# A change to a kernel

A Trainium2 kernel in Tile for eight cores. Each change is traced through the code before it is run; then its result is given, and at the end why.

## The inputs

From the reference program:

~~~python
kernel_name = 'mk_seq_preln_d1_jaxref_r8_f16ede'
~~~

The reference program's inputs, by name, type and shape, before any split over the cores:

~~~text
L0_attn_x: bfloat16 [8, 256, 256]
L0_attn_Wq: bfloat16 [256, 256]
L0_attn_bq: bfloat16 [256]
L0_attn_Wk: bfloat16 [256, 256]
L0_attn_bk: bfloat16 [256]
L0_attn_Wv: bfloat16 [256, 256]
L0_attn_bv: bfloat16 [256]
L0_attn_Wo: bfloat16 [256, 256]
L0_attn_bo: bfloat16 [256]
L0_ffn_router_w: bfloat16 [256, 8]
L0_ffn_w1: bfloat16 [8, 256, 1024]
L0_ffn_w2: bfloat16 [8, 512, 256]
L0_ffn_w_gate: bfloat16 [256, 1024]
L0_ffn_w_up: bfloat16 [256, 1024]
L0_ffn_w_down: bfloat16 [1024, 256]
~~~

## The kernel

This version passes the check below.

~~~python
import concourse.bass as bass
import concourse.tile as tile
from concourse import mybir
from concourse.dve_ops import TENSOR_MUL_SAT
from concourse.kernels.custom_comms.operand import get_peer_info
from concourse.libnrt import ArmIdentity
from concourse.masks import make_identity
AF = mybir.ActivationFunctionType
ALU = mybir.AluOpType
ET = mybir.EngineType
BF = mybir.dt.bfloat16
F16 = mybir.dt.float16
F32 = mybir.dt.float32
I32 = mybir.dt.int32
U32 = mybir.dt.uint32
GROUPS = [list(range(8))]
BIG = 3.0e38
def input_shard_spec():
    return {"L0_attn_x": (("core_a", "core_b", "hbm"), None, None)}
def kernel(tc: tile.TileContext, ins: dict, outs: list) -> None:
    nc = tc.nc
    out = outs[0]
    by_logical = {a.logical: a.pa for a in (ArmIdentity(k, n=128) for k in range(128))}
    x_d = ins["L0_attn_x"]
    with tc.sbuf_pool(name="w", bufs=1) as wp, tc.sbuf_pool(name="a", bufs=1) as ap, tc.sbuf_pool(
        name="t", bufs=3
    ) as tp, tc.psum_pool(name="ps", bufs=1) as ps, tc.manual_schedule(
        engines={ET.PE, ET.Activation, ET.DVE, ET.SP, ET.Pool}
    ):
        xt = ap.tile([128, 2, 256], BF, name="xt")
        wraw = {n: wp.tile([128, 2, 256], BF, name=f"wr_{n}") for n in "kvqo"}
        ball = ap.tile([128, 4, 256], BF, name="ball")
        nc.vector.memset(ball[:].bitcast(F32), 0.0)
        brow = {n: ball[:, i, :] for i, n in enumerate("kqvo")}
        wr = ap.tile([128, 2, 8], BF, name="wr")
        def load_w(n):
            nc.sync.dma_start(out=wraw[n][:], in_=ins[f"L0_attn_W{n}"][:, :].rearrange("(j p) d -> p j d", p=128))
        def load_b(n, eng):
            eng.dma_start(out=brow[n][0:1], in_=ins[f"L0_attn_b{n}"][:].unsqueeze(0))
        def load_k(name, src, nk):
            t = wp.tile([128, nk, src.shape[-1]], BF, name=name)
            nc.sync.dma_start(out=t[:], in_=src.rearrange("(k p) e -> p k e", p=128))
            return t
        nc.sync.dma_start(out=xt[:], in_=x_d[0].rearrange("(j p) d -> p j d", p=128))
        load_w("k")
        load_w("v")
        load_w("q")
        wg = load_k("wg", ins["L0_ffn_w_gate"][:, :], 2)
        load_b("q", nc.sync)
        load_w("o")
        load_b("o", nc.sync)
        nc.sync.dma_start(out=wr[:], in_=ins["L0_ffn_router_w"][:, :].rearrange("(k p) e -> p k e", p=128))
        wu = load_k("wu", ins["L0_ffn_w_up"][:, :], 2)
        w1, w2 = [], []
        for e in range(8):
            if e == 6:
                wd = load_k("wd", ins["L0_ffn_w_down"][:, :], 8)
            w1.append(load_k(f"w1_{e}", ins["L0_ffn_w1"][e], 2))
            w2.append(load_k(f"w2_{e}", ins["L0_ffn_w2"][e], 4))
        zb = ap.tile([128, 512], BF, name="zb")
        nc.vector.memset(zb[:].bitcast(F32), 0.0)
        onesb = ap.tile([128, 256], BF, name="onesb")
        nc.vector.memset(onesb[:], 1.0)
        m1 = ap.tile([128, 1], F32, name="m1")
        nc.vector.memset(m1[:], -1.0)
        eps = ap.tile([128, 1], F32, name="eps")
        nc.vector.memset(eps[:], 1e-5)
        nc.scalar.preload_act_table_set("natural_log_exp_and_others")
        nc.vector.memset(ball[32:33, 0:2, :], 1.0)
        for n in "kv":
            load_b(n, nc.gpsimd)
        ident = ap.tile([128, 128], BF, name="ident")
        make_identity(nc, ident[:])
        uinc = ap.tile([128, 256], BF, name="uinc")
        nc.gpsimd.affine_select(uinc[:], onesb[:], pattern=[[1, 256]], compare_op=ALU.is_ge, fill=0.0, base=0, channel_multiplier=-1)
        ustr = ap.tile([128, 128], BF, name="ustr")
        nc.gpsimd.affine_select(ustr[:], onesb[:, 0:128], pattern=[[1, 128]], compare_op=ALU.is_gt, fill=0.0, base=0, channel_multiplier=-1)
        turn = {"g": 0, "u": 0}
        def bank(where, shape=(128, 2, 256), dt=F32):
            if where in turn:
                turn[where] += 1
                where = (0 if where == "g" else 2) + (turn[where] + 1) % 2
            return ps.tile(list(shape), dt, name=f"b{where}")
        def clear(t, n=1):
            for _ in range(n):
                nc.tensor.matmul(t[:].rearrange("p a b -> p (a b)"), lhsT=zb[:, 0:128], rhs=zb[:], start=True, stop=True)
        y5 = bank(5)
        clear(y5, 4)
        wT = {}
        wps = {}
        def transpose_w(n, where):
            wps[n] = bank(where, dt=BF)
            for et in range(2):
                for k in range(2):
                    nc.tensor.transpose(wps[n][:, k, et * 128:(et + 1) * 128], wraw[n][:, et, k * 128:(k + 1) * 128], ident[:])
            wT[n] = wp.tile([128, 2, 256], BF, name=f"wT_{n}")
        def stats(src, tag):
            st = tp.tile([128, 6], F32, name=f"st{tag}")
            nc.vector.bn_stats(st[:], src)
            mv = tp.tile([128, 2], F32, name=f"mv{tag}")
            nc.vector.bn_aggr(mv[:], st[:])
            rs = tp.tile([128, 1], F32, name=f"rs{tag}")
            ln = tp.tile([128, 1], F32, name=f"ln{tag}")
            nc.scalar.activation(ln[:], mv[:, 1:2], AF.Ln, bias=eps[:])
            nc.scalar.activation(rs[:], ln[:], AF.Exp, scale=-0.5)
            return mv, rs
        def norm(dst, src, mv, rs):
            nc.vector.tensor_scalar(dst, src, mv[:, 0:1], rs[:], ALU.subtract, ALU.mult)
        def tok(j):
            return slice(j * 128, (j + 1) * 128)
        def transpose_tok(src, j, where):
            p_ = bank(where, (128, 2, 128), BF)
            for k in range(2):
                nc.tensor.transpose(p_[:, k, :], src[:, j, k * 128:(k + 1) * 128], ident[:])
            return p_
        xn = ap.tile([128, 2, 256], BF, name="xn")
        xnT = ap.tile([128, 2, 256], BF, name="xnT")
        transpose_w("k", 0)
        clear(y5, 1)
        transpose_w("v", 2)
        mr = [stats(xt[:, j, :], "1") for j in range(2)]
        for j in range(2):
            norm(xn[:, j, :], xt[:, j, :], *mr[j])
        xp = [transpose_tok(xn, 0, 7), transpose_tok(xn, 1, 3)]
        nc.scalar.activation(wT["k"][:], wps["k"][:], AF.Copy)
        nc.vector.tensor_copy(xnT[:, :, tok(0)], xp[0][:])
        nc.vector.tensor_copy(xnT[:, :, tok(1)], xp[1][:])
        nc.scalar.activation(wT["v"][:], wps["v"][:], AF.Copy)
        transpose_w("q", 1)
        nc.vector.tensor_copy(wT["q"][:], wps["q"][:])
        f32t = lambda name: ap.tile([128, 2, 256], F32, name=name)
        ek, eq, phk, phq = f32t("ek"), f32t("eq"), f32t("phk"), f32t("phq")
        kv = ap.tile([128, 2, 256], BF, name="kv")
        def proj_tok(n, j, where):
            p_ = bank(where, (128, 256))
            for k in range(2):
                nc.tensor.matmul(p_[:], lhsT=xnT[:, k, tok(j)], rhs=wT[n][:, k, :], start=(k == 0), stop=False)
            nc.tensor.matmul(p_[:], lhsT=onesb[:, 0:128], rhs=brow[n], start=False, stop=True)
            return p_
        pk = [proj_tok("k", 0, 6)]
        pv = [proj_tok("v", 0, 4)]
        pk.append(proj_tok("k", 1, 0))
        pv.append(proj_tok("v", 1, 2))
        nc.scalar.activation(ek[:, 0, :], pk[0][:], AF.Exp, bias=m1[:])
        nc.scalar.activation(ek[:, 1, :], pk[1][:], AF.Exp, bias=m1[:])
        pq = []
        for et, where in enumerate((7, 1)):
            p_ = bank(where, (128, 256))
            for k in range(2):
                nc.tensor.matmul(p_[:], lhsT=wT["q"][:, k, tok(et)], rhs=xnT[:, k, :], start=(k == 0), stop=False)
            nc.tensor.matmul(p_[:], lhsT=brow["q"][:, tok(et)], rhs=onesb[:], start=False, stop=True)
            pq.append(p_)
        for i in range(2):
            nc.scalar.activation(eq[:, i, :], pq[i][:], AF.Exp, bias=m1[:])
        for j in range(2):
            nc.vector.scalar_tensor_tensor(phk[:, j, :], ek[:, j, :], 1.0, pk[j][:], ALU.min, ALU.max)
        for j in range(2):
            nc.vector.tensor_tensor(kv[:, j, :], phk[:, j, :], pv[j][:], ALU.mult)
        for et in range(2):
            nc.vector.scalar_tensor_tensor(phq[:, et, :], eq[:, et, :], 1.0, pq[et][:], ALU.min, ALU.max)
        transpose_w("o", 3)
        nc.scalar.activation(wT["o"][:], wps["o"][:], AF.Copy, scale=0.25)
        ctx = ap.tile([128, 2, 256], BF, name="ctx")
        pcs = [bank(6, (128, 256)), bank(4, (128, 256))]
        for et in range(2):
            nc.tensor.matmul(pcs[et][:], lhsT=kv[:, 0, tok(et)], rhs=uinc[:], start=True, stop=False)
            nc.tensor.matmul(pcs[et][:, 128:256], lhsT=kv[:, 1, tok(et)], rhs=uinc[:, 0:128], start=False, stop=True)
            nc.vector.tensor_tensor(ctx[:, et, :], phq[:, et, :], pcs[et][:], ALU.mult)
        x1 = ap.tile([128, 2, 256], F32, name="x1")
        px1 = [bank(0, (128, 256)), bank(2, (128, 256))]
        for j in range(2):
            nc.tensor.matmul(px1[j][:], lhsT=onesb[:, 0:128], rhs=brow["o"], start=True, stop=False)
            nc.tensor.matmul(px1[j][:], lhsT=ident[:], rhs=xt[:, j, :], start=False, stop=False)
        h = ap.tile([128, 2, 256], BF, name="h")
        hT = ap.tile([128, 2, 256], BF, name="hT")
        mr = []
        for j in range(2):
            for k in range(2):
                nc.tensor.matmul(px1[j][:], lhsT=ctx[:, k, tok(j)], rhs=wT["o"][:, k, :], start=False, stop=(k == 1))
            mr.append(stats(px1[j][:], "2"))
        for j in range(2):
            norm(h[:, j, :], px1[j][:], *mr[j])
        nc.scalar.preload_act_table_set("silu_and_others")
        clear(y5, 7)
        y4 = bank(4)
        clear(y4, 1)
        ytiles = [y4, y5]
        xp = [transpose_tok(h, 0, 7), transpose_tok(h, 1, 3)]
        for j in range(2):
            nc.vector.tensor_copy(hT[:, :, tok(j)], xp[j][:])
        for j in range(2):
            nc.scalar.activation(x1[:, j, :], px1[j][:], AF.Copy)
        iota8 = ap.tile([128, 2, 2, 8], F32, name="iota8")
        nc.gpsimd.iota(iota8[:], pattern=[[0, 4], [1, 8]], base=0, channel_multiplier=0, allow_small_or_imprecise_dtypes=True)
        iota = ap.tile([128, 512], F16, name="iota")
        nc.gpsimd.iota(iota[:], pattern=[[1, 512]], base=0, channel_multiplier=0, allow_small_or_imprecise_dtypes=True)
        iotam = ap.tile([128, 256], F16, name="iotam")
        nc.gpsimd.iota(iotam[:], pattern=[[1, 256]], base=-1024, channel_multiplier=0, allow_small_or_imprecise_dtypes=True)
        um = ap.tile([128, 128], BF, name="um")
        umt = ap.tile([128, 128], BF, name="umt")
        nc.gpsimd.tensor_scalar(umt[:], ident[:], -1024.0, None, ALU.mult)
        nc.gpsimd.tensor_tensor(um[:], umt[:], ustr[:], ALU.add)
        every = [ap.tile([128, 8, 256], BF, name=f"every{j}") for j in range(2)]
        pl = bank(7, (128, 2, 8))
        for j in range(2):
            for k in range(2):
                nc.tensor.matmul(pl[:, j, :], lhsT=hT[:, k, j * 128:(j + 1) * 128], rhs=wr[:, k, :], start=(k == 0), stop=(k == 1))
        mx = ap.tile([128, 2, 8], F32, name="mx")
        ix = ap.tile([128, 2, 8], U32, name="ix")
        for j in range(2):
            nc.vector.max(mx[:, j, :], pl[:, j, :])
        for j in range(2):
            nc.vector.max_index(ix[:, j, :], mx[:, j, :], pl[:, j, :])
        oh = ap.tile([128, 2, 2, 8], F32, name="oh")
        gt = ap.tile([128, 2, 2, 8], F32, name="gt")
        ixb = ix[:, :, 0:2].rearrange("p j c -> p c j").unsqueeze(3).broadcast_to([128, 2, 2, 8])
        nc.vector.tensor_tensor(oh[:], iota8[:], ixb, ALU.is_equal)
        nc.vector.tensor_tensor(gt[:], iota8[:], ixb, ALU.is_gt)
        mg = ap.tile([128, 2, 2, 8], BF, name="mg")
        nc.vector.tensor_tensor(mg[:, :, 0, :], oh[:, 0], oh[:, 1], ALU.add)
        nc.vector.tensor_tensor(mg[:, :, 1, :], gt[:, 0], gt[:, 1], ALU.add)
        dl = ap.tile([128, 2], F32, name="dl")
        nc.vector.tensor_tensor(dl[:], mx[:, :, 0], mx[:, :, 1], ALU.subtract)
        th = ap.tile([128, 2], F32, name="th")
        nc.scalar.activation(th[:], dl[:], AF.Tanh, scale=0.5)
        acts = ap.tile([128, 8, 256], BF, name="acts")
        glu_pending = []
        def glu_mm(m):
            g = bank("g")
            u = bank("u")
            for dst, w in ((g, wg), (u, wu)):
                for i in range(2):
                    for k in range(2):
                        c = (m + i) * 128
                        nc.tensor.matmul(dst[:, i, :], lhsT=w[:, k, c:c + 128], rhs=hT[:, k, :], start=(k == 0), stop=(k == 1))
            sg = tp.tile([128, 2, 256], BF, name="sg")
            nc.scalar.activation(sg[:], g[:], AF.Silu)
            glu_pending.append((m, sg, u))
        def glu_mul():
            m, sg, u = glu_pending.pop(0)
            nc.vector.tensor_tensor(acts[:, m:m + 2, :], sg[:], u[:], ALU.mult)
        glu_mm(0)
        pp = bank(7, (128, 2, 2, 8))
        pc = bank(6, (1, 2, 8))
        for j in range(2):
            nc.tensor.matmul(pc[:].rearrange("p a b -> p (a b)"), lhsT=onesb[:, 0:1], rhs=mg[:, j].rearrange("p a b -> p (a b)"), start=(j == 0), stop=(j == 1))
        first = True
        for c in range(2):
            for j in range(2):
                mms = [(um if c == 0 else ustr, mg[:, j, 0, :])]
                if j:
                    mms.append((onesb, mg[:, 0, 0, :]))
                if c:
                    mms += [(onesb, mg[:, 0, 1, :]), (onesb, mg[:, 1, 1, :])]
                for w, r in mms:
                    nc.tensor.matmul(pp[:, c, j, :], lhsT=w[:, 0:128], rhs=r, start=first, stop=False, skip_group_check=True)
                    first = False
        tab = ap.tile([1, 2, 8], I32, name="tab")
        nc.vector.tensor_scalar(tab[:, 0, :], pc[:, 0, :], 1.0, None, ALU.max)
        nc.vector.tensor_copy(tab[:, 1, :], pc[:, 1, :])
        pos = ap.tile([128, 2, 2, 8], F32, name="pos")
        nc.vector.tensor_copy(pos[:], pp[:])
        def load(row, eng, lo, hi):
            return nc.values_load_multi_w_load_instructions(
                tab[0:1, row, :], [eng], min_val=lo, max_val=hi,
                skip_runtime_bounds_check_because="counts and offsets of 512 sorted pairs")[1]
        P = ap.tile([128, 8, 2, 256], BF, name="P")
        def make_p(e):
            eng = nc.vector if e < 4 else nc.gpsimd
            for j in range(2):
                eng.tensor_scalar(P[:, e, j, :], iotam[:], pos[:, 0, j, e:e + 1], None, ALU.is_equal)
        make_p(0)
        glu_mul()
        glu_mm(2)
        make_p(1)
        glu_mul()
        glu_mm(4)
        make_p(2)
        glu_mul()
        for e in range(4, 6):
            make_p(e)
        cval, sh, sa, sd = {}, [], [], []
        npe = load(0, ET.PE, 1, 256)
        nac = load(0, ET.Activation, 1, 256)
        ndv = load(0, ET.DVE, 1, 256)
        oac = load(1, ET.Activation, 0, 512)
        odv = load(1, ET.DVE, 0, 512)
        for regs, eng, n, pat in ((sh, nc.tensor, npe, lambda v: [(1, v)]), (sa, nc.scalar, nac, lambda v: [(1, v), (256, 2)]),
                                  (sd, nc.vector, ndv, lambda v: [(256, 2), (1, v)])):
            regs += [eng.shape_register(e) for e in range(8)]
            for e in range(0, 8, 4):
                eng.move_shape(regs[e:e + 4], [pat(n[i]) for i in range(e, e + 4)])
        xe, acte = [None] * 8, [None] * 8
        yb = [ap.tile([128, 768], BF, name=f"yb{k}") for k in range(2)]
        def gather(e):
            px = bank(7)
            for k in range(2):
                for j in range(2):
                    nc.tensor.matmul(px[:, k, :].shape_from_register(sh[e]), lhsT=h[:, j, k * 128:(k + 1) * 128],
                                     rhs=P[:, e, j, :].shape_from_register(sh[e]), start=(j == 0), stop=(j == 1))
            xe[e] = tp.tile([128, 2, 256], BF, name="xe")
            nc.scalar.activation(xe[e][:].shape_from_register(sa[e]), px[:].shape_from_register(sa[e]), AF.Copy)
        def expert_in(e):
            act = acte[e] = tp.tile([128, 4, 256], BF, name="acte")
            for m in range(0, 4, 2):
                g = bank("g")
                u = bank("u")
                for dst, c0 in ((g, 0), (u, 512)):
                    for i in range(2):
                        for k in range(2):
                            c = c0 + (m + i) * 128
                            nc.tensor.matmul(
                                dst[:, i, :].shape_from_register(sh[e]), lhsT=w1[e][:, k, c:c + 128],
                                rhs=xe[e][:, k, :].shape_from_register(sh[e]), start=(k == 0), stop=(k == 1))
                sg = tp.tile([128, 2, 256], BF, name="sg")
                nc.scalar.activation(sg[:].shape_from_register(sa[e]), g[:].shape_from_register(sa[e]), AF.Silu)
                av, uv, sv = (t.rearrange("p i n -> p n i").shape_from_register(sd[e]) for t in (act[:, m:m + 2, :], u[:], sg[:]))
                nc.vector.custom_op(TENSOR_MUL_SAT, out=av, in0=uv, in1=sv, s0=BIG, s1=-BIG)
        def expert_out(e):
            y = ytiles[e % 2]
            for k in range(2):
                for m in range(4):
                    nc.tensor.matmul(y[:, k, :].shape_from_register(sh[e]), lhsT=w2[e][:, m, k * 128:(k + 1) * 128],
                                     rhs=acte[e][:, m, :].shape_from_register(sh[e]), start=(m == 0), stop=(m == 3))
            nc.scalar.activation(yb[0][:, bass.ds(oac[e], 256)], y[:, 0, :], AF.Copy)
            nc.vector.tensor_copy(yb[1][:, bass.ds(odv[e], 256)], y[:, 1, :])
        gather(0)
        glu_mm(6)
        glu_mul()
        make_p(3)
        gather(1)
        expert_in(0)
        slot = ap.tile([128, 2, 2], F32, name="slot")
        sl = ap.tile([128, 2, 2, 8], F32, name="sl")
        for c in range(2):
            nc.vector.tensor_tensor(sl[:, c], oh[:, c], pos[:, 1], ALU.mult)
        nc.vector.tensor_reduce(slot[:], sl[:], mybir.AxisListType.X, ALU.add)
        s12 = ap.tile([128, 2, 2], F32, name="s12")
        nc.vector.tensor_scalar(s12[:, 0, :], th[:], 0.5, 0.5, ALU.mult, ALU.add)
        nc.vector.tensor_scalar(s12[:, 1, :], th[:], -0.5, 0.5, ALU.mult, ALU.add)
        Pw = ap.tile([128, 2, 512], BF, name="Pw")
        pw = [[ap.tile([128, 512], BF, name=f"pw{j}{c}") for c in range(2)] for j in range(2)]
        def make_pw(j):
            for c in range(2):
                nc.vector.tensor_scalar(pw[j][c][:], iota[:], slot[:, c, j:j + 1], s12[:, c, j:j + 1], ALU.is_equal, ALU.mult)
            nc.gpsimd.tensor_tensor(Pw[:, j, :], pw[j][0][:], pw[j][1][:], ALU.add)
        ST = ap.tile([128, 4, 256], BF, name="ST")
        pf = None
        def down(j):
            for m in range(8):
                nc.tensor.matmul(pf[j][:], lhsT=acts[:, m, tok(j)], rhs=wd[:, m, :], start=(m == 0), stop=False, skip_group_check=True)
        ys = [ap.tile([128, 2, 256], BF, name=f"ys{i}") for i in range(2)]
        def y_rows(i, where, eng):
            p_ = bank(where, dt=BF)
            for s in range(2):
                for k in range(2):
                    nc.tensor.transpose(p_[:, s, k * 128:(k + 1) * 128], yb[k][:, (2 * i + s) * 128:(2 * i + s + 1) * 128], ident[:])
            eng(ys[i][:], p_[:])
        def scatter(i, j):
            for s in range(2):
                nc.tensor.matmul(pf[j][:], lhsT=ST[:, 2 * i + s, tok(j)], rhs=ys[i][:, s, :], start=False, stop=(i == 1 and s == 1), skip_group_check=True)
        for e in range(7):
            if e == 1:
                for j in range(2):
                    make_pw(j)
                for i in range(6, 8):
                    make_p(i)
            if e < 6:
                gather(e + 2)
            expert_in(e + 1)
            expert_out(e)
            if e == 3:
                pst = bank(6, (128, 4, 256), BF)
                for s in range(4):
                    for j in range(2):
                        nc.tensor.transpose(pst[:, s, tok(j)], Pw[:, j, s * 128:(s + 1) * 128], ident[:])
                nc.scalar.activation(ST[:, 0:2, :], pst[:, 0:2, :], AF.Copy)
                nc.vector.tensor_copy(ST[:, 2:4, :], pst[:, 2:4, :])
        pf = [bank(6, (128, 256)), bank(7, (128, 256))]
        down(0)
        y_rows(0, 0, nc.vector.tensor_copy)
        expert_out(7)
        for j in range(2):
            if j:
                down(1)
            scatter(0, j)
        y_rows(1, 2, nc.vector.tensor_copy)
        mine = [ap.tile([128, 256], BF, name=f"mine{j}") for j in range(2)]
        for j in range(2):
            scatter(1, j)
            nc.vector.tensor_tensor(mine[j][:], pf[j][:], x1[:, j, :], ALU.add)
        with tc.collective(replica_groups=GROUPS, shared_outs=[t[:] for t in every], sems=2) as cc:
            for arm in tc.SwitchCoreId([ET.Pool, ET.SP], n=128):
                r = arm.logical % 8
                root = by_logical[arm.logical - r]
                if r == 0:
                    cc.wait_entry_barrier(synchronizes=[])
                    peers = [by_logical[arm.logical + i] for i in range(1, 8)]
                    total = sum(bin(get_peer_info(p, root).peer_dma_mask).count("1") for p in peers)
                    for j in range(2):
                        cc.wait_inc(cc.sems[j], total, acquire=[every[j][:]])
                    for j in range(2):
                        o = out[:, tok(j), :].rearrange("r p d -> p r d")
                        nc.sync.dma_start(out=o[:, 0, :], in_=mine[j][:])
                        nc.sync.dma_start(out=o[:, 1:8, :], in_=every[j][:, 1:8, :])
                else:
                    to = get_peer_info(arm.pa, root)
                    for j in range(2):
                        cc.remote_dma(every[j][:, r, :], mine[j][:], remote_sem=cc.sems[j], pid=to.peer_pid,
                                      routing_id=to.peer_routing_id, dma_engine_mask=to.peer_dma_mask)
~~~

## The check

Each version is built for the chip and then run in the instruction-level simulator with its race detector on. The run must end, and the outputs must be finite and agree with the reference within bounds. A version can fail by a data race, a semaphore race, a deadlock, NaN or inf, wrong values, a read of memory that it has not written, or a refusal by the build. The simulator fills memory that was never written with NaN and refuses most reads of bytes that still belong to an earlier tile. Tile gives a tile its slot at its first write; tiles of one tag take their slots in the order in which the code first writes them, while other ready work may be reordered; a deadlock over slots is found when the kernel is built.

## Change 1, to the kernel above

~~~diff
--- before.py
+++ after.py
@@ -51,12 +51,13 @@
         load_b("o", nc.sync)
         nc.sync.dma_start(out=wr[:], in_=ins["L0_ffn_router_w"][:, :].rearrange("(k p) e -> p k e", p=128))
         wu = load_k("wu", ins["L0_ffn_w_up"][:, :], 2)
-        w1, w2 = [], []
+        w1, w2, wd = [], [], []
         for e in range(8):
-            if e == 6:
-                wd = load_k("wd", ins["L0_ffn_w_down"][:, :], 8)
+            if e == 7:
+                wd.append(load_k("wd0", ins["L0_ffn_w_down"][0:512, :], 4))
             w1.append(load_k(f"w1_{e}", ins["L0_ffn_w1"][e], 2))
             w2.append(load_k(f"w2_{e}", ins["L0_ffn_w2"][e], 4))
+        wd.append(load_k("wd1", ins["L0_ffn_w_down"][512:1024, :], 4))
         zb = ap.tile([128, 512], BF, name="zb")
         nc.vector.memset(zb[:].bitcast(F32), 0.0)
         onesb = ap.tile([128, 256], BF, name="onesb")
@@ -194,12 +195,8 @@
         nc.gpsimd.iota(iota8[:], pattern=[[0, 4], [1, 8]], base=0, channel_multiplier=0, allow_small_or_imprecise_dtypes=True)
         iota = ap.tile([128, 512], F16, name="iota")
         nc.gpsimd.iota(iota[:], pattern=[[1, 512]], base=0, channel_multiplier=0, allow_small_or_imprecise_dtypes=True)
-        iotam = ap.tile([128, 256], F16, name="iotam")
-        nc.gpsimd.iota(iotam[:], pattern=[[1, 256]], base=-1024, channel_multiplier=0, allow_small_or_imprecise_dtypes=True)
-        um = ap.tile([128, 128], BF, name="um")
-        umt = ap.tile([128, 128], BF, name="umt")
-        nc.gpsimd.tensor_scalar(umt[:], ident[:], -1024.0, None, ALU.mult)
-        nc.gpsimd.tensor_tensor(um[:], umt[:], ustr[:], ALU.add)
+        xall = ap.tile([128, 2, 768], BF, name="xall")
+        nc.gpsimd.memset(xall[:, :, 512:768], 0.0)
         every = [ap.tile([128, 8, 256], BF, name=f"every{j}") for j in range(2)]
         pl = bank(7, (128, 2, 8))
         for j in range(2):
@@ -225,61 +222,64 @@
         nc.scalar.activation(th[:], dl[:], AF.Tanh, scale=0.5)
         acts = ap.tile([128, 8, 256], BF, name="acts")
         glu_pending = []
-        def glu_mm(m):
+        def glu_mm(m, u):
             g = bank("g")
-            u = bank("u")
             for dst, w in ((g, wg), (u, wu)):
                 for i in range(2):
                     for k in range(2):
                         c = (m + i) * 128
                         nc.tensor.matmul(dst[:, i, :], lhsT=w[:, k, c:c + 128], rhs=hT[:, k, :], start=(k == 0), stop=(k == 1))
-            sg = tp.tile([128, 2, 256], BF, name="sg")
+            sg = tp.tile([128, 2, 256], BF, name="sg", bufs=4)
             nc.scalar.activation(sg[:], g[:], AF.Silu)
             glu_pending.append((m, sg, u))
         def glu_mul():
             m, sg, u = glu_pending.pop(0)
             nc.vector.tensor_tensor(acts[:, m:m + 2, :], sg[:], u[:], ALU.mult)
-        glu_mm(0)
-        pp = bank(7, (128, 2, 2, 8))
+        glu_mm(0, bank("u"))
+        pp = bank(7, (128, 2, 8))
         pc = bank(6, (1, 2, 8))
         for j in range(2):
             nc.tensor.matmul(pc[:].rearrange("p a b -> p (a b)"), lhsT=onesb[:, 0:1], rhs=mg[:, j].rearrange("p a b -> p (a b)"), start=(j == 0), stop=(j == 1))
         first = True
-        for c in range(2):
-            for j in range(2):
-                mms = [(um if c == 0 else ustr, mg[:, j, 0, :])]
-                if j:
-                    mms.append((onesb, mg[:, 0, 0, :]))
-                if c:
-                    mms += [(onesb, mg[:, 0, 1, :]), (onesb, mg[:, 1, 1, :])]
-                for w, r in mms:
-                    nc.tensor.matmul(pp[:, c, j, :], lhsT=w[:, 0:128], rhs=r, start=first, stop=False, skip_group_check=True)
-                    first = False
+        for j in range(2):
+            mms = [(ustr, mg[:, j, 0, :]), (onesb, mg[:, 0, 1, :]), (onesb, mg[:, 1, 1, :])]
+            if j:
+                mms.append((onesb, mg[:, 0, 0, :]))
+            for w, r in mms:
+                nc.tensor.matmul(pp[:, j, :], lhsT=w[:, 0:128], rhs=r, start=first, stop=False, skip_group_check=True)
+                first = False
         tab = ap.tile([1, 2, 8], I32, name="tab")
         nc.vector.tensor_scalar(tab[:, 0, :], pc[:, 0, :], 1.0, None, ALU.max)
         nc.vector.tensor_copy(tab[:, 1, :], pc[:, 1, :])
-        pos = ap.tile([128, 2, 2, 8], F32, name="pos")
-        nc.vector.tensor_copy(pos[:], pp[:])
+        slot = ap.tile([128, 2, 2], F32, name="slot")
+        sl = ap.tile([128, 2, 2, 8], F32, name="sl")
+        nc.vector.tensor_tensor(sl[:], oh[:], pp[:].unsqueeze(1).broadcast_to([128, 2, 2, 8]), ALU.mult)
+        nc.vector.tensor_reduce(slot[:], sl[:], mybir.AxisListType.X, ALU.add)
+        P = ap.tile([128, 2, 512], BF, name="P")
+        pj = [[ap.tile([128, 512], BF, name=f"pj{j}{c}") for c in range(2)] for j in range(2)]
+        for j in range(2):
+            for c in range(2):
+                nc.vector.tensor_scalar(pj[j][c][:], iota[:], slot[:, c, j:j + 1], None, ALU.is_equal)
+            (nc.vector if j else nc.gpsimd).tensor_tensor(P[:, j, :], pj[j][0][:], pj[j][1][:], ALU.add)
+        s12 = ap.tile([128, 2, 2], BF, name="s12")
+        nc.vector.tensor_scalar(s12[:, 0, :], th[:], 0.5, 0.5, ALU.mult, ALU.add)
+        nc.vector.tensor_scalar(s12[:, 1, :], th[:], -0.5, 0.5, ALU.mult, ALU.add)
         def load(row, eng, lo, hi):
             return nc.values_load_multi_w_load_instructions(
                 tab[0:1, row, :], [eng], min_val=lo, max_val=hi,
                 skip_runtime_bounds_check_because="counts and offsets of 512 sorted pairs")[1]
-        P = ap.tile([128, 8, 2, 256], BF, name="P")
-        def make_p(e):
-            eng = nc.vector if e < 4 else nc.gpsimd
-            for j in range(2):
-                eng.tensor_scalar(P[:, e, j, :], iotam[:], pos[:, 0, j, e:e + 1], None, ALU.is_equal)
-        make_p(0)
+        glu_mm(2, bank("u"))
         glu_mul()
-        glu_mm(2)
-        make_p(1)
+        glu_mm(4, y4)
         glu_mul()
-        glu_mm(4)
-        make_p(2)
-        glu_mul()
-        for e in range(4, 6):
-            make_p(e)
-        cval, sh, sa, sd = {}, [], [], []
+        px = [bank(6, (128, 512)), bank(7, (128, 512))]
+        for j in (1, 0):
+            for k in range(2):
+                nc.tensor.matmul(px[k][:], lhsT=h[:, j, k * 128:(k + 1) * 128], rhs=P[:, j, :], start=(j == 1), stop=(j == 0))
+        nc.scalar.activation(xall[:, 0, 0:512], px[0][:], AF.Copy)
+        nc.vector.tensor_copy(xall[:, 1, 0:512], px[1][:])
+        glu_mm(6, y5)
+        sh, sa, sd = [], [], []
         npe = load(0, ET.PE, 1, 256)
         nac = load(0, ET.Activation, 1, 256)
         ndv = load(0, ET.DVE, 1, 256)
@@ -292,14 +292,9 @@
                 eng.move_shape(regs[e:e + 4], [pat(n[i]) for i in range(e, e + 4)])
         xe, acte = [None] * 8, [None] * 8
         yb = [ap.tile([128, 768], BF, name=f"yb{k}") for k in range(2)]
-        def gather(e):
-            px = bank(7)
-            for k in range(2):
-                for j in range(2):
-                    nc.tensor.matmul(px[:, k, :].shape_from_register(sh[e]), lhsT=h[:, j, k * 128:(k + 1) * 128],
-                                     rhs=P[:, e, j, :].shape_from_register(sh[e]), start=(j == 0), stop=(j == 1))
+        def rows_in(e):
             xe[e] = tp.tile([128, 2, 256], BF, name="xe")
-            nc.scalar.activation(xe[e][:].shape_from_register(sa[e]), px[:].shape_from_register(sa[e]), AF.Copy)
+            nc.vector.tensor_copy(xe[e][:], xall[:, :, bass.ds(odv[e], 256)])
         def expert_in(e):
             act = acte[e] = tp.tile([128, 4, 256], BF, name="acte")
             for m in range(0, 4, 2):
@@ -317,77 +312,76 @@
                 av, uv, sv = (t.rearrange("p i n -> p n i").shape_from_register(sd[e]) for t in (act[:, m:m + 2, :], u[:], sg[:]))
                 nc.vector.custom_op(TENSOR_MUL_SAT, out=av, in0=uv, in1=sv, s0=BIG, s1=-BIG)
         def expert_out(e):
-            y = ytiles[e % 2]
+            y = (ytiles[e % 2][:, 0, :], ytiles[e % 2][:, 1, :] if e < 7 else y3[:, 1, :])
             for k in range(2):
                 for m in range(4):
-                    nc.tensor.matmul(y[:, k, :].shape_from_register(sh[e]), lhsT=w2[e][:, m, k * 128:(k + 1) * 128],
+                    nc.tensor.matmul(y[k].shape_from_register(sh[e]), lhsT=w2[e][:, m, k * 128:(k + 1) * 128],
                                      rhs=acte[e][:, m, :].shape_from_register(sh[e]), start=(m == 0), stop=(m == 3))
-            nc.scalar.activation(yb[0][:, bass.ds(oac[e], 256)], y[:, 0, :], AF.Copy)
-            nc.vector.tensor_copy(yb[1][:, bass.ds(odv[e], 256)], y[:, 1, :])
-        gather(0)
-        glu_mm(6)
+            nc.scalar.activation(yb[0][:, bass.ds(oac[e], 256)], y[0], AF.Copy)
+            if e % 2:
+                nc.vector.tensor_copy(yb[1][:, bass.ds(odv[e], 256)], y[1])
+            else:
+                nc.scalar.activation(yb[1][:, bass.ds(oac[e], 256)], y[1], AF.Copy)
+        rows_in(0)
+        rows_in(1)
         glu_mul()
-        make_p(3)
-        gather(1)
         expert_in(0)
-        slot = ap.tile([128, 2, 2], F32, name="slot")
-        sl = ap.tile([128, 2, 2, 8], F32, name="sl")
-        for c in range(2):
-            nc.vector.tensor_tensor(sl[:, c], oh[:, c], pos[:, 1], ALU.mult)
-        nc.vector.tensor_reduce(slot[:], sl[:], mybir.AxisListType.X, ALU.add)
-        s12 = ap.tile([128, 2, 2], F32, name="s12")
-        nc.vector.tensor_scalar(s12[:, 0, :], th[:], 0.5, 0.5, ALU.mult, ALU.add)
-        nc.vector.tensor_scalar(s12[:, 1, :], th[:], -0.5, 0.5, ALU.mult, ALU.add)
-        Pw = ap.tile([128, 2, 512], BF, name="Pw")
-        pw = [[ap.tile([128, 512], BF, name=f"pw{j}{c}") for c in range(2)] for j in range(2)]
-        def make_pw(j):
-            for c in range(2):
-                nc.vector.tensor_scalar(pw[j][c][:], iota[:], slot[:, c, j:j + 1], s12[:, c, j:j + 1], ALU.is_equal, ALU.mult)
-            nc.gpsimd.tensor_tensor(Pw[:, j, :], pw[j][0][:], pw[j][1][:], ALU.add)
+        glu_mul()
         ST = ap.tile([128, 4, 256], BF, name="ST")
+        sw = ap.tile([128, 4], F32, name="sw")
+        ys = ap.tile([128, 4, 256], BF, name="ys")
         pf = None
-        def down(j):
-            for m in range(8):
-                nc.tensor.matmul(pf[j][:], lhsT=acts[:, m, tok(j)], rhs=wd[:, m, :], start=(m == 0), stop=False, skip_group_check=True)
-        ys = [ap.tile([128, 2, 256], BF, name=f"ys{i}") for i in range(2)]
-        def y_rows(i, where, eng):
-            p_ = bank(where, dt=BF)
-            for s in range(2):
+        def down(i, j):
+            for m in range(4):
+                nc.tensor.matmul(pf[j][:], lhsT=acts[:, 4 * i + m, tok(j)], rhs=wd[i][:, m, :], start=(i == 0 and m == 0), stop=(i == 1 and m == 3), skip_group_check=True)
+        def y_rows(i):
+            for s in (2 * i, 2 * i + 1):
+                p_ = bank("u" if s % 2 else "g", (128, 256), BF)
                 for k in range(2):
-                    nc.tensor.transpose(p_[:, s, k * 128:(k + 1) * 128], yb[k][:, (2 * i + s) * 128:(2 * i + s + 1) * 128], ident[:])
-            eng(ys[i][:], p_[:])
+                    nc.tensor.transpose(p_[:, k * 128:(k + 1) * 128], yb[k][:, s * 128:(s + 1) * 128], ident[:])
+                if s % 2:
+                    nc.vector.tensor_scalar(ys[:, s, :], p_[:], sw[:, s:s + 1], None, ALU.mult)
+                else:
+                    nc.scalar.activation(ys[:, s, :], p_[:], AF.Copy, scale=sw[:, s:s + 1])
         def scatter(i, j):
-            for s in range(2):
-                nc.tensor.matmul(pf[j][:], lhsT=ST[:, 2 * i + s, tok(j)], rhs=ys[i][:, s, :], start=False, stop=(i == 1 and s == 1), skip_group_check=True)
+            for s in (2 * i, 2 * i + 1):
+                nc.tensor.matmul(pf[j][:], lhsT=ST[:, s, tok(j)], rhs=ys[:, s, :], start=False, stop=False, skip_group_check=True)
         for e in range(7):
-            if e == 1:
+            if e < 6:
+                rows_in(e + 2)
+            if e == 6:
+                expert_out(e)
+                pf = [bank(6, (128, 256)), bank(7, (128, 256))]
+                down(0, 0)
+                y_rows(0)
+                down(0, 1)
                 for j in range(2):
-                    make_pw(j)
-                for i in range(6, 8):
-                    make_p(i)
-            if e < 6:
-                gather(e + 2)
-            expert_in(e + 1)
-            expert_out(e)
-            if e == 3:
-                pst = bank(6, (128, 4, 256), BF)
+                    scatter(0, j)
+                expert_in(e + 1)
+            else:
+                expert_in(e + 1)
+                expert_out(e)
+            if e == 2:
+                pst = [bank(6, (128, 2, 256), BF), bank(7, (128, 2, 256), BF)]
                 for s in range(4):
                     for j in range(2):
-                        nc.tensor.transpose(pst[:, s, tok(j)], Pw[:, j, s * 128:(s + 1) * 128], ident[:])
-                nc.scalar.activation(ST[:, 0:2, :], pst[:, 0:2, :], AF.Copy)
-                nc.vector.tensor_copy(ST[:, 2:4, :], pst[:, 2:4, :])
-        pf = [bank(6, (128, 256)), bank(7, (128, 256))]
-        down(0)
-        y_rows(0, 0, nc.vector.tensor_copy)
+                        nc.tensor.transpose(pst[s // 2][:, s % 2, tok(j)], P[:, j, s * 128:(s + 1) * 128], ident[:])
+                nc.scalar.activation(ST[:, 0:2, :], pst[0][:], AF.Copy)
+                nc.vector.tensor_copy(ST[:, 2:4, :], pst[1][:])
+                psw = bank(6, (128, 4))
+                for s in range(4):
+                    for i in range(4):
+                        nc.tensor.matmul(psw[:, s:s + 1], lhsT=pj[i // 2][i % 2][:, s * 128:(s + 1) * 128], rhs=s12[:, i % 2, i // 2:i // 2 + 1],
+                                         start=(s == 0 and i == 0), stop=False, skip_group_check=True)
+                nc.vector.tensor_copy(sw[:], psw[:])
+        y3 = bank("u")
+        clear(y3, 1)
         expert_out(7)
-        for j in range(2):
-            if j:
-                down(1)
-            scatter(0, j)
-        y_rows(1, 2, nc.vector.tensor_copy)
+        y_rows(1)
         mine = [ap.tile([128, 256], BF, name=f"mine{j}") for j in range(2)]
         for j in range(2):
             scatter(1, j)
+            down(1, j)
             nc.vector.tensor_tensor(mine[j][:], pf[j][:], x1[:, j, :], ALU.add)
         with tc.collective(replica_groups=GROUPS, shared_outs=[t[:] for t in every], sems=2) as cc:
             for arm in tc.SwitchCoreId([ET.Pool, ET.SP], n=128):
~~~

### Trace

1. Hunks in diff order.
 - Loads: `wd` becomes two tiles, `wd0` and `wd1`, each [128,4,256], on the SP queue.
 - Setup: `iotam`, `um`, `umt` go; `xall` [128,2,768] BF comes, with a Pool memset of columns 512:768.
 - Routing: `glu_mm` takes `u` as an argument and `sg` asks `bufs=4`; `pp` shrinks to (128,2,8); `slot`, `sl`, `P`, `pj`, `s12` (now BF) move early; `px` in banks 6 and 7 fills `xall`; `y4` and `y5` serve as `u` for m=4 and m=6.
 - `gather` becomes `rows_in`, a DVE copy from `xall` at `odv[e]`.
 - Output: `expert_out` splits its copies by parity and uses `y3` for e=7; `ys` is scaled by `sw`; `pst` and `psw` use banks 6 and 7; `down` is in halves; the loop tail is reordered.

2. Weights. `load_k("wd0", ...[0:512, :], 4)` puts row 128k+p at [p,k]. `down(i, j)` pairs `acts[:, 4 * i + m, ...]` with `wd[i][:, m, :]`, so i=1, m=0 uses block 4 and row 512. Both tiles are loaded before use, and the total bytes are unchanged.

3. Positions. `mms` for j=0 is `ustr` on `mg[:,0,0]` plus `onesb` on both `mg[:, *, 1]`: the rank within the tile plus the count of pairs with a smaller expert. j=1 adds all of tile 0. Only the first matmul has start=True; the Trainium skill's PSUM page says a later write overwrites where the bit is clear and adds where it is set. Columns 8:16 are therefore overwritten by j=1's first matmul and then added to. Correct, with integers at most 512 exact in fp32.

4. `slot`. `oh` is [p,c,j,8]; `pp[:].unsqueeze(1).broadcast_to([128, 2, 2, 8])` gives [p,c (step 0),j,8]. The axes match, and only one input is PSUM. The sum over X yields [p,c,j]. `pp` has no reader after `sl`.

5. `P` and `pj`. `iota[:]` is F16 0..511, exact in that range, compared with an F32 pointer scalar. The two choices of a token have distinct slots, so the sum remains 0/1. Pool adds j=0 and DVE adds j=1, all in SBUF. Every slot 0..511 is used by exactly one pair.

6. Gather. `px[k]` is (128,512) F32, exactly 2 KiB, one bank. j runs 1 then 0 with start on 1 and stop on 0. Banks 6 and 7 held `pc` and `pp`, whose last readers (`tab` and `sl`) come earlier in the code. Each column is one bf16 row of `h`, reproduced exactly.

7. Is every byte of `xall` that `rows_in` reads written? Columns 0:512 come from ACT (row 0) and DVE (row 1), and 512:768 from the Pool memset. The largest offset is 512, and 512+256=768 is the end. Odd offsets are 2-byte aligned, as the SBUF page requires for bf16. `odv` is loaded on DVE before `rows_in(0)`. In bounds and written.

8. Banks in turn. glu(0): g=b0, u=b2. glu(2): b1, b3. glu(4): g=b0, u=y4 in b4. glu(6): g=b1, u=y5 in b5. expert_in(0): b0/b2 then b1/b3. Under the fixed engine order, does a next tile's first write precede the prior tile's last read in the code? u(0) in b2 is read by the first `glu_mul()` and u(2) in b3 by the second, both before `expert_in(0)`. The third `glu_mul()` reads y4 before `expert_in(0)`; the fourth reads y5 after it and before loop e=0. `expert_out(0)` writes y4 only in that loop, and y5 waits until e=1. No slot cycle.

9. `sg` slots: sg0, sg2, sg4, sg6, then two per expert. With four slots expert_in(0)'s pair reuses sg0's and sg2's, whose muls are earlier. With three, sg6 reuses sg0's, and the expert pair reuses sg2's and sg4's, also already read. Either count works. Whether the builder accepts `bufs=4` at one call and the default 3 at the other is not shown; this remains a small uncertainty.

10. `xe` and `acte`, three slots each. `rows_in(3)` reuses xe0's slot at e=1; `expert_in(0)` read it before the loop. `acte` has at most two live. At e=6 `expert_out(6)` comes before `expert_in(7)`. No cycle.

11. Stale columns in y4/y5. `expert_out` writes count columns and copies 256. The rest holds finite glu values or an earlier expert's output in the same tile. In `yb` this tail lies past the expert's own rows, and the next expert starts exactly there and overwrites it. A count of 0 is raised to 1, giving one junk column that is also overwritten. The tail of expert 7 starts at 512, which nobody reads. Values hold.

12. Does `y_rows(0)` at e=6, before expert 7, read finished rows? It reads slots 0..255. Expert 7 has at most 256 pairs, since a token's two choices differ, so it starts at 256 or later. Slots 0..255 are final after expert 6.

13. `yb[1]` is now written by ACT for even e and by DVE for odd e, at overlapping register offsets. The two tables `oac` and `odv` are loaded from the same row of `tab`. The accesses are to one tile, and the write-after-write between engines is of the kind Tile orders; no hand-made semaphore is involved.

14. Tail banks. Before e=6's additions g has turned 18 times and u 16. `y_rows(0)`: g 19 is b0, u 17 is b2. `expert_in(7)`: g b1, u b3, then g b0, u b2. `y3` is u 20, b3, whose `custom_op` reader is earlier. `y_rows(1)`: g 22 is b1, u 21 is b2. y3 stays undisturbed. `clear(y3, 1)` writes all 512 columns before the 256-column copy. The name `y3` is evaluated only when e is 7.

15. Weights by slot. `psw[:, s]` sums `pj[j][c]` transposed times `s12[:, c, j]`, with i//2=j and i%2=c, which match the builders of both tiles. One start clears the bank; columns 1..3 find clear bits and overwrite first. `s12` in BF costs about 2^-9 relative, as the old BF `pw` did. `psw` takes b6 after ACT has read `pst[0]`. `sw` is written at e=2, long before `y_rows`.

16. Is scaling legal? ACT `scale=sw[:, s:s+1]` is a [P,1] pointer; the ScalarE page allows scale as a per-partition pointer. DVE reads bf16 PSUM with an F32 scalar and writes SBUF. The extra bf16 rounding of `ys` is small.

17. `ST` transposes the unweighted `P`, and `ys` carries the weight, so the product equals the old one. `pst` tiles are 1 KiB each in separate banks, read by ACT and DVE respectively.

18. `pf` accumulation: `down(0, j)` starts each bank at m=0; both scatters and `down(1, j)` add with no other start in b6 or b7. The read of `pf[j]` follows `down(1, j)`. All 8 blocks and 4 slot groups are added once.

19. Removed names: `make_p`, `pos`, `Pw`, `pw`, `um` and `iotam` have no remaining reader. SBUF shrinks by the 8 KiB `P` against 3 KiB `xall` and at most 1 KiB of `sg`.

20. Weighing: no fault was found. The riskiest new access is the early `y_rows(0)` on `yb`, closed by the expert count being at most 256, which puts expert 7 at slot 256 or later. The mixed `bufs` on `sg` is the remaining doubt. The forecast is a pass.

Verdict before the run: it passes the check (chance of passing: 82 in 100).

### Result

The version was refused by the build.

~~~text
AssertionError: In a pool, same tags must have the same bufs, align_bytes and offset, but bufs 3 != 4 or align_bytes 32 != 32 or offset None != None for sg
~~~

## Trying a fix

Step 9 left this as its doubt. The assertion's bufs 3 is the `tp` pool default that the `sg` of `expert_in` takes, and its 4 is the `bufs=4` that the change wrote in `glu_mm`. A repair that leaves both under the tag `sg` has to give both one count; `bufs=4` in `expert_in` keeps the added slot.

~~~diff
--- before.py
+++ after.py
@@ -308,5 +308,5 @@
                                 dst[:, i, :].shape_from_register(sh[e]), lhsT=w1[e][:, k, c:c + 128],
                                 rhs=xe[e][:, k, :].shape_from_register(sh[e]), start=(k == 0), stop=(k == 1))
-                sg = tp.tile([128, 2, 256], BF, name="sg")
+                sg = tp.tile([128, 2, 256], BF, name="sg", bufs=4)
                 nc.scalar.activation(sg[:].shape_from_register(sa[e]), g[:].shape_from_register(sa[e]), AF.Silu)
                 av, uv, sv = (t.rearrange("p i n -> p n i").shape_from_register(sd[e]) for t in (act[:, m:m + 2, :], u[:], sg[:]))
~~~

Both calls for tag `sg` then ask four slots, so the assertion has nothing to compare unequal. The fourth slot costs 1 KiB per partition, less than the removed `P` freed. Slots are reused only after earlier multiplications in DVE order. The refusal hid everything later: the per-partition `scale` with `AF.Copy`, the reordered banks and the `yb` accesses remain untested, but the recount of banks and bytes shows no fault. Chance of passing: 84 in 100.

The patched version passed the check.

The pass confirms that `bufs` was the only mismatch on `sg` and that nothing the refusal hid, such as `scale=sw[:, s:s+1]` with `AF.Copy`, fails the check; the patched version was not run on a chip. The patch cures the fault for the check and gives up no part of the change. Dropping `bufs=4` in `glu_mm` would be another place to mend, at the price of the fourth slot; no run tested it.

## Why change 1 failed

The rule comes from the message: in a pool, tiles of one tag must agree in `bufs`, `align_bytes` and `offset`. A `tile()` call that gives no `bufs` takes the pool's. Before the change neither `sg` line gave one, so both took the count of `tp` and agreed. With the patch both lines describe one ring of slots.

On a chip. The build refuses this version, so no program exists and nothing reaches a chip.

The trace in hindsight. Step 9 met the place and let it go: "Whether the builder accepts `bufs=4` at one call and the default 3 at the other is not shown; this remains a small uncertainty." It checked that either count avoids a slot cycle, but one tag cannot have two counts: its tiles share one set of slots. Step 20 then carried the doubt into a pass at 82.

Step 14's counts of the turns for g and u hold, and so do the banks that it gives.

Step 19 leaves out the new `P` (2 KiB), `pj` (4 KiB) and `ys` (2 KiB), but they match the old `Pw`, `pw` and `ys` byte for byte, so its finding that SBUF shrinks holds. The patched version's fourth `sg` slot is the 1 KiB per partition that the step allowed for.

To carry over. When a change adds or alters `bufs=`, `align_bytes=` or `offset=` in one `tile()` call, list every other call in that pool that ends up with the same tag (here both take it from the name `sg`) and check that each ends up with the same value; a call that omits `bufs` takes the pool's.
